# A change to a kernel

A Trainium2 kernel in raw Bass. Each change is traced through the code before it is run; then its result is given, and at the end why.

## The inputs

From the reference program:

~~~python
kernel_name = 'mk_cond_seq_d4_seqx_r4_3f8c28'
~~~

The reference program's inputs, by name, type and shape:

~~~text
x: float32 [64, 64, 256]
cond_1024: float32 [64, 256]
mask_BxS_bk1: bool [64, 64]
L0_cond_norm1_w: float32 [256]
L0_cond_film1_w: float32 [256, 512]
L0_cond_film1_b: float32 [512]
L0_cond_q_w: float32 [256, 256]
L0_cond_q_b: float32 [256]
L0_cond_k_w: float32 [256, 256]
L0_cond_k_b: float32 [256]
L0_cond_v_w: float32 [256, 256]
L0_cond_v_b: float32 [256]
L0_cond_proj_w: float32 [256, 256]
L0_cond_proj_b: float32 [256]
L0_cond_norm2_w: float32 [256]
L0_cond_film2_w: float32 [256, 512]
L0_cond_film2_b: float32 [512]
L0_cond_mlp_w1: float32 [256, 1024]
L0_cond_mlp_b1: float32 [1024]
L0_cond_mlp_w2: float32 [1024, 256]
L0_cond_mlp_b2: float32 [256]
L1_cond_g1: float32 [256]
L1_cond_g2: float32 [256]
L1_cond_w_qkv: float32 [256, 768]
L1_cond_b_qkv: float32 [768]
L1_cond_w_ao: float32 [256, 256]
L1_cond_b_ao: float32 [256]
L1_cond_w_fc: float32 [256, 2048]
L1_cond_b_fc: float32 [2048]
L1_cond_w_fo: float32 [1024, 256]
L1_cond_b_fo: float32 [256]
L1_cond_w_t1: float32 [256, 512]
L1_cond_b_t1: float32 [512]
L1_cond_w_t2: float32 [256, 1024]
L1_cond_b_t2: float32 [1024]
L2_cond_W_mod: float32 [256, 1536]
L2_cond_b_mod: float32 [1536]
L2_cond_W_qkv: float32 [256, 3072]
L2_cond_W_out: float32 [1024, 256]
L2_cond_b_out: float32 [256]
L2_cond_W1: float32 [256, 1024]
L2_cond_b1: float32 [1024]
L2_cond_W2: float32 [1024, 256]
L2_cond_b2: float32 [256]
L3_cond_qkv_w: float32 [768, 256]
L3_cond_qkv_b: float32 [768]
L3_cond_proj_w: float32 [256, 256]
L3_cond_proj_b: float32 [256]
L3_cond_fc1_w: float32 [1024, 256]
L3_cond_fc1_b: float32 [1024]
L3_cond_fc2_w: float32 [256, 1024]
L3_cond_fc2_b: float32 [256]
L3_cond_ada_w: float32 [1536, 256]
L3_cond_ada_b: float32 [1536]
~~~

## The kernel

This version passes the check below. Parts that the changes do not touch are left out, as marked.

~~~python
from contextlib import ExitStack
import numpy as np
import concourse.bass as bass
from concourse import mybir
ALU = mybir.AluOpType
ACT = mybir.ActivationFunctionType
AX = mybir.AxisListType
F32 = mybir.dt.float32
F32R = mybir.dt.float32r
U8 = mybir.dt.uint8
P = 128
S = 64
D = 256
DC = D // P
BLK = 512
SEQ = BLK // S
TILES = BLK // P
PAIRS = 8
HID = 8
HW = 17
MASKED = 4e9
CREDIT = 2
PHASES = [(kind, layer) for layer in range(4) for kind in ("attn", "mlp")]
UP = {("attn", 0): DC * 768, ("mlp", 0): DC * 1024, ("attn", 1): DC * 1280, ("mlp", 1): DC * 2048,
      ("attn", 2): DC * 3072, ("mlp", 2): DC * 1024, ("attn", 3): DC * 768, ("mlp", 3): DC * 1024}
DOWN = {(kind, layer): (8 if kind == "mlp" or layer == 2 else 2) * D for kind, layer in PHASES}
EPS = (1e-6, float(np.finfo(np.float32).eps), 1e-5, 1e-6)
SCORE_SCALE = (1 / 16, 1 / 4, 1 / 8, 1 / 4)
MOD = {("attn", 0): (0, 2, None), ("mlp", 0): (4, 6, None), ("attn", 1): (10, 8, None), ("mlp", 1): (14, 12, None),
       ("attn", 2): (18, 16, 20), ("mlp", 2): (24, 22, 26), ("attn", 3): (30, 28, 32), ("mlp", 3): (36, 34, 38)}
MODS = 40
MOD_COLS = {"film": DC * 1024, "t1": DC * 512, "mod2": DC * 1536, "mod3": DC * 1536, "t2": DC * 1024}
VEC = {}
for _name, _n in (("mod_b", MODS), ("t1_b", 4), ("norm", 8),
# ... lines 35 to 37 left out
                  ("q3", 2), ("k3", 2), ("v3", 2), ("o3", 2), ("u3", 8), ("d3", 2),
                  ("even", 1), ("odd", 1), ("cos", S), ("sin", S), ("ident", P)):
    VEC[_name] = (sum(n for _, n in VEC.values()), _n)
VECS = sum(n for _, n in VEC.values())
def order_of(kind, layer):
    prev = lambda s, k=0: (s, k, -1)
    own = lambda s, k=0: (s, k, 0)
    nxt = lambda s, k=0: (s, k, 1)
    if kind == "mlp":
        return [own("up", 2), own("share"), prev("back"), own("down", 0), own("up", 3), own("down", 1), nxt("stats"),
                own("up", 4), own("down", 2), nxt("norm"), own("up", 5), own("down", 3), nxt("turn"),
                own("up", 6), own("down", 4), own("up", 7), own("down", 5), nxt("split"), own("down", 6),
                nxt("up", 0), own("down", 7), nxt("up", 1)]
    if layer == 0:
        return [own("scores"), nxt("stats"), own("v", 0), nxt("norm"), own("v", 1), own("share"), nxt("turn"),
                own("even_out"), prev("proj"), own("probs_t"), nxt("split"), prev("back"), nxt("q", 0), own("pv"),
                nxt("q", 1), nxt("k", 0), nxt("k", 1)]
    if layer in (1, 3):
        return [own("scores", 0), prev("probs_t", 7), own("q", 1), prev("pv", 6), own("share"),
                own("scores", 1), own("probs_t", 0), own("v", 0), prev("pv", 7), own("v", 1), nxt("stats"),
                own("scores", 2), own("probs_t", 1), prev("merge"), own("k", 1), own("pv", 0), nxt("norm"),
                own("scores", 3), own("probs_t", 2), prev("proj"), own("pv", 1), nxt("turn"),
                own("scores", 4), own("probs_t", 3), prev("back"), own("pv", 2), nxt("split"),
                own("scores", 5), own("probs_t", 4), own("pv", 3), nxt("q", 0),
                own("scores", 6), own("probs_t", 5), own("pv", 4), nxt("k", 0),
                own("scores", 7), own("probs_t", 6), own("pv", 5)]
    body = [own("scores", 0), prev("even_out", 7), own("q", 1), own("k", 1), prev("pv", 6), prev("pv2", 6),
            prev("probs_t", 7), prev("proj", 5), own("v", 0), prev("pv", 7), prev("pv2", 7), own("v", 1),
            own("scores", 1), own("even_out", 0), prev("proj", 6), own("v", 2), own("v", 3), own("share"),
            own("q", 2), own("k", 2), own("probs_t", 0), own("v", 4), prev("proj", 7), own("v", 5), own("v", 6),
            own("v", 7), prev("back")]
    for p in range(2, PAIRS):
        body += [own("scores", p), own("even_out", p - 1), own("pv", p - 2), own("pv2", p - 2)]
        body += [own("q", p + 1), own("k", p + 1)] if p < 7 else []
        body += {2: [nxt("stats")], 4: [nxt("norm")], 6: [nxt("turn")]}.get(p, [])
        body += [own("probs_t", p - 1)]
        body += [own("proj", p - 3)] if p >= 3 else []
    return body + [nxt("split"), nxt("q", 0), nxt("k", 0)]
def fills_of(kind, layer):
    body = order_of(kind, layer)
    fills = [("turn", 0), ("turn", 1)]
    for off in (1, 0, -1):
        for s, k, o in body:
            if o == off and s in ("q", "k", "v"):
                fills += [(s, k)] * (2 if layer == 1 and s != "v" else 1)
    return fills
# ... lines 84 to 98 left out
    if layer in (0, 2):
# ... lines 100 to 102 left out
    if layer in (1, 3):
# ... lines 104 to 111 left out
NAMES = sorted({name for ph in PHASES for name in counts_of(*ph)})
def build(nc, x_in, cond_in, mask_k_in, mask_q_in, vec_in, modw_in, weights_in, out, phases=len(PHASES)):
    batch = cond_in.shape[2]
    blocks = batch // SEQ
    tiles = blocks * TILES
    before = {name: [0] for name in NAMES}
    for ph in range(len(PHASES)):
        for name in NAMES:
            before[name].append(before[name][-1] + blocks * counts_of(*PHASES[ph]).get(name, 0))
    def n_at(name, ph, b, k):
        return b * counts_of(*PHASES[ph]).get(name, 0) + (CREDIT + before[name][ph] + k)
    with ExitStack() as ctx:
        sem = {name: ctx.enter_context(nc.semaphore(name)) for name in NAMES}
        x_loaded = ctx.enter_context(nc.semaphore("x_loaded"))
        vec_loaded = ctx.enter_context(nc.semaphore("vec_loaded"))
        modw_loaded = [ctx.enter_context(nc.semaphore(f"modw_loaded{i}")) for i in range(5)]
        mask_loaded = ctx.enter_context(nc.semaphore("mask_loaded"))
        w_staged = ctx.enter_context(nc.semaphore("w_staged"))
        w_hi_done = ctx.enter_context(nc.semaphore("w_hi_done"))
        w_ready = ctx.enter_context(nc.semaphore("w_ready"))
        consts_ready = ctx.enter_context(nc.semaphore("consts_ready"))
        keys_zeroed = ctx.enter_context(nc.semaphore("keys_zeroed"))
        zeroed = ctx.enter_context(nc.semaphore("zeroed"))
        mod_mm = ctx.enter_context(nc.semaphore("mod_mm"))
        mod_act = ctx.enter_context(nc.semaphore("mod_act"))
        mod_dve = ctx.enter_context(nc.semaphore("mod_dve"))
        waits_passed = ctx.enter_context(nc.semaphore("waits_passed"))
        stored = ctx.enter_context(nc.semaphore("stored"))
        at = [nc.sbuf_base + (-nc.sbuf_base) % 32]
        def place(name, shape, dt, where=None):
            size = int(np.prod(shape[1:])) * (1 if dt == U8 else 4)
            size += -size % 32
            offset = at[0] if where is None else where
            if where is None:
                at[0] += size
            assert offset + size <= nc.sbuf_usable_end, (name, offset, size)
            return nc.alloc_sbuf_tensor_at(name, shape, dt, offset=offset)
# ... lines 149 to 165 left out
        ri = place("ri", [P, 2, SEQ], F32)
        mask_q8 = place("mask_q8", [P, batch], U8)
        work = at[0]
        pb = place("pb", [P, 2, BLK], F32)
        pt = place("pt", [P, 2, BLK], F32)
        at_hi = place("at_hi", [P, 2, BLK], F32R)
        at_lo = place("at_lo", [P, 2, BLK], F32R)
        rot_at = at[0]
        q2_sb = place("q2_sb", [P, 2, BLK], F32)
        k2_sb = place("k2_sb", [P, 2, BLK], F32)
        wa, wb = at[0], at[0] + 65536
        assert wb + 49152 <= nc.sbuf_usable_end
        hid32 = place("hid32", [P, 2, BLK], F32, work)
        hid_hi = place("hid_hi", [P, 2, BLK], F32R, work + 4096)
        hid_lo = place("hid_lo", [P, 2, BLK], F32R, work + 8192)
        gate_in = place("gate_in", [P, BLK], F32, work + 12288)
        w_hi, w_lo = [], []
        for ph, (kind, layer) in enumerate(PHASES):
            cols = UP[kind, layer] + DOWN[kind, layer]
            base = wa if kind == "attn" else wb
            w_hi.append(place(f"w_hi{ph}", [P, cols], F32R, base))
            w_lo.append(place(f"w_lo{ph}", [P, cols], F32R, base + 4 * cols))
        free = wa + 8 * 3072
        qb = place("qb", [P, DC, SEQ, 2, S], F32, free)
        kk = place("kk", [P, DC, BLK], F32, free + 8192)
        kx = place("kx", [P, DC, SEQ, 4, S], F32, free + 8192)
        vb = place("vb", [P, TILES, 2, 2 * PAIRS * HW], F32, free + 8192 + 16384)
        on = place("on", [P, SEQ, P], F32, free + 8192 + 16384 + 8704)
        rot = place("rot", [P, 2, 2, BLK], F32, rot_at)
        assert free + 8192 + 16384 + 8704 + 4096 <= wb
        free3 = wa + 8 * 2048
        mask_k8 = place("mask_k8", [P, blocks * BLK], U8, free3)
        q0_sb = place("q0_sb", [P, DC, BLK], F32, free)
        v0_sb = place("v0_sb", [P, TILES, D], F32, free + 12288)
        mask_bad = place("mask_bad", [P, blocks * BLK], U8, free3 + 4096)
# ... lines 201 to 206 left out
        psum = ctx.enter_context(nc.psum_tensor("psum", [P, 8, 512], F32))
        A_BANK, S_BANK, T_BANK, O_BANK, W_BANK = 0, 2, 4, 5, 6
# ... lines 209 to 214 left out
        def col(name, k=0, n=1):
            o = VEC[name][0] + k
            return vec[:, o:o + n]
        ident = col("ident", 0, P)
        def by_seq(ap):
            return ap.rearrange("p (b k) -> p b k", k=S)
        def over_tokens(per_seq):
            return per_seq.unsqueeze(2).to_broadcast([per_seq.shape[0], per_seq.shape[1], S])
        def modulation(slot, c, b):
            return over_tokens(mod[:, slot + c, bass.ds(b * SEQ, SEQ)])
        def run_blocks(eng, ph, stage_of):
            body = order_of(*PHASES[ph])
            def iteration(i):
                for s, k, off in body:
                    if 0 <= i + off < blocks:
                        stage_of(ph, s, k, i + off)
            iteration(-1)
            iteration(0)
            with eng.Fori(1, blocks - 1) as i:
                for s, k, off in body:
                    stage_of(ph, s, k, i + off)
            iteration(blocks - 1)
            iteration(blocks)
        def a_slot(ph, s, k):
            return fills_of(*PHASES[ph]).index((s, k))
        def wait_alone(eng, semaphore, value):
            eng.wait_ge(semaphore, value)
            eng.sem_inc(waits_passed, 1)
        def last_h_reader(ph, b):
            if PHASES[ph][0] == "mlp":
                return sem["s_full1"], n_at("s_full1", ph, b, 0)
            return sem["a_full1"], n_at("a_full1", ph, b, 0)
        block = ctx.enter_context(nc.Block())
        @block.sync
        def _(sp):
            for name in NAMES:
                sp.sem_inc(sem[name], CREDIT)
            sp.dma_start(vec[:, :], vec_in).then_inc(vec_loaded, 16)
            sp.dma_start(cond[:, :, :], cond_in).then_inc(vec_loaded, 16)
            o = 0
            for i, (name, cols) in enumerate(MOD_COLS.items()):
                sp.dma_start(modw[:, o:o + cols], modw_in[:, o:o + cols]).then_inc(modw_loaded[i], 16)
                o += cols
            sp.dma_start(xres[:, :, :], x_in.rearrange("t p d -> p t d")).then_inc(x_loaded, 16)
            sp.dma_start(mask_q8[:, :], mask_q_in).then_inc(mask_loaded, 16)
            for ph in range(phases):
                cols = (UP[PHASES[ph]] + DOWN[PHASES[ph]]) // blocks
                parts = -(-cols // 1024)
                part = cols // parts
                if ph == 6:
                    sp.wait_ge(sem["x_done"], n_at("x_done", 5, 0, 1))
                    sp.dma_start(mask_k8[:, :], mask_k_in.partition_broadcast(P)).then_inc(mask_loaded, 16)
                done = sum((UP[PHASES[q]] + DOWN[PHASES[q]]) // part_of(q, blocks) for q in range(ph))
                for i in range(blocks * parts):
                    n = done + i
                    if n >= 1:
                        sp.wait_ge(w_ready, n)
                    sp.dma_start(stage[:, 0:part], weights_in[ph][:, i * part:(i + 1) * part]).then_inc(w_staged, 16)
            last = phases - 1
            with sp.Fori(0, blocks) as b:
                sp.wait_ge(sem["x_done"], n_at("x_done", last, b, 1 + 1))
                sp.dma_start(out.rearrange("t p d -> p t d")[:, bass.ds(b * TILES, TILES), :],
                             xres[:, bass.ds(b * TILES, TILES), :]).then_inc(stored, 16)
            sp.wait_ge(stored, 16 * blocks)
        @block.tensor
        def _(pe):
# ... lines 281 to 286 left out
            def mod_product(name, rhs, banks):
                n_out = MOD_COLS[name] // DC // P
                for m in range(n_out):
                    dst = psum[:, banks + m // 8, (m % 8) * batch:(m % 8) * batch + batch]
                    for kc in range(DC):
                        w = woff[name] + kc * (MOD_COLS[name] // DC) + m * P
                        ins = nc.tensor.matmul(dst, modw[:, w:w + P], rhs[:, kc, :], start=kc == 0, stop=kc == DC - 1)
                ins.then_inc(mod_mm, 1)
# ... lines 295 to 306 left out
            def weight(ph, part, kc, o, n=P):
                key = PHASES[ph]
                if part == "up":
                    c = kc * (UP[key] // DC) + o
                else:
                    c = UP[key] + kc * D + o
                return w_hi[ph][:, c:c + n], w_lo[ph][:, c:c + n]
            def project(dst, pairs, start=True, stop=True):
                for j, ((s_hi, s_lo), (m_hi, m_lo)) in enumerate(pairs):
                    nc.tensor.matmul(dst, s_lo, m_hi, start=start and j == 0, stop=False)
                    nc.tensor.matmul(dst, s_hi, m_lo, start=False, stop=False)
                    ins = nc.tensor.matmul(dst, s_hi, m_hi, start=False, stop=stop and j == len(pairs) - 1)
                return ins
            def fill_a(ph, b, n):
                pe.wait_ge(sem[f"a_free{n % 2}"], n_at(f"a_free{n % 2}", ph, b, n // 2))
                return acc_a[n % 2]
            def up_rows(ph, b, n, o):
                ins = project(fill_a(ph, b, n), [(weight(ph, "up", kc, o), (h_hi[:, kc, :], h_lo[:, kc, :]))
                                                 for kc in range(DC)])
                ins.then_inc(sem[f"a_full{n % 2}"], 1)
            def stage_of(ph, s, k, b):
                kind, layer = PHASES[ph]
                c, j, slot = k // 4, k % 4, k % 2
                if s == "turn":
                    pe.wait_ge(sem["normed"], n_at("normed", ph, b, 1))
                    for m in range(DC):
                        dst = fill_a(ph, b, m)
                        for t in range(TILES):
                            ins = nc.tensor.transpose(dst[:, t * P:(t + 1) * P], xn[:, t, m * P:(m + 1) * P], ident)
                        ins.then_inc(sem[f"a_full{m}"], 1)
                elif s in ("q", "k") and kind == "attn":
                    n = a_slot(ph, s, k)
                    pe.wait_ge(sem["h"], n_at("h", ph, b, 2))
# ... lines 340 to 388 left out
                elif s == "probs_t":
                    ready = "even" if layer in (0, 2) else "probs"
                    pe.wait_ge(sem[ready], n_at(ready, ph, b, k + 1))
                    pe.wait_ge(sem["probs_t"], n_at("probs_t", ph, b, k))
                    for t in range(TILES):
                        ins = nc.tensor.transpose(probs_tp[:, t * P:(t + 1) * P], pb[:, slot, t * P:(t + 1) * P], ident)
                    ins.then_inc(sem["t_full"], 1)
                elif s == "pv" and layer == 0:
                    pe.wait_ge(sem["probs_t"], n_at("probs_t", ph, b, 1))
                    pe.wait_ge(sem["v"], n_at("v", ph, b, 2))
                    pe.wait_ge(sem["x_done"], n_at("x_done", ph, b, 1))
                    for m in range(DC):
                        for t in range(TILES):
# ... lines 402 to 404 left out
                elif s == "pv" and layer in (1, 3):
                    pe.wait_ge(sem["probs_t"], n_at("probs_t", ph, b, k + 1))
                    pe.wait_ge(sem["v"], n_at("v", ph, b, 4))
                    if slot == 0:
# ... lines 409 to 417 left out
                elif s in ("pv", "pv2"):
                    g = 0 if s == "pv" else 1
                    if g == 0:
                        pe.wait_ge(sem["probs_t"], n_at("probs_t", ph, b, k + 1))
                        pe.wait_ge(sem["v"], n_at("v", ph, b, 8))
                        wait_alone(pe, sem["o_free"], n_at("o_free", ph, b, k))
# ... lines 424 to 434 left out
                elif s == "merge":
                    pe.wait_ge(sem["o_free"], n_at("o_free", ph, b, PAIRS // 2))
                    pe.wait_ge(sem["x_done"], n_at("x_done", ph, b, 1))
                    for g in range(SEQ):
                        ins = nc.tensor.transpose(wide[:, g // 4, (g % 4) * P:(g % 4 + 1) * P], on[:, g, :], ident)
                    ins.then_inc(sem["w_full"], 1)
                elif s == "proj" and layer == 2:
                    pe.wait_ge(sem["att"], n_at("att", ph, b, k + 1))
                    if k == 0:
                        pe.wait_ge(sem["x_done"], n_at("x_done", ph, b, 1))
                    for m in range(DC):
                        ins = project(wide[:, m, :], [(weight(ph, "down", k, m * P), (at_hi[:, slot, :], at_lo[:, slot, :]))],
# ... lines 447 to 466 left out
                elif s == "down":
# ... lines 468 to 470 left out
                    for m in range(DC):
                        ins = project(wide[:, m, :], [(weight(ph, "down", k, m * P), (hid_hi[:, slot, :], hid_lo[:, slot, :]))],
                                      start=k == 0, stop=k == HID - 1)
                    ins.then_inc(sem["down"], 1)
                elif s == "back":
                    pe.wait_ge(sem["out_rows"], n_at("out_rows", ph, b, 2))
                    if kind == "mlp":
                        pe.wait_ge(sem["x_done"], n_at("x_done", ph, b, 1))
                    dst = mlp_back if kind == "mlp" else wide
                    for t in range(TILES):
                        for m in range(DC):
                            o = (t % 2) * D + m * P
                            ins = nc.tensor.transpose(dst[:, t // 2, o:o + P], y[:, m, t * P:(t + 1) * P], ident)
                    ins.then_inc(sem["back" if kind == "mlp" else "w_full"], 1)
            for ph in range(phases):
                pe.wait_ge(sem["x_done"], n_at("x_done", ph, 0, 1))
                pe.wait_ge(w_ready, sum((UP[PHASES[q]] + DOWN[PHASES[q]]) // part_of(q, blocks) for q in range(ph + 1)))
                run_blocks(pe, ph, stage_of)
        @block.scalar
        def _(act):
            act.wait_ge(vec_loaded, 32)
            nc.scalar.activation(cond_silu[:, :, :], cond[:, :, :], ACT.Silu).then_inc(mod_act, 1)
            act.wait_ge(mod_mm, 2)
            for kc in range(DC):
                nc.scalar.activation(t1_g[:, kc, :], psum[:, 1, (2 + kc) * batch:(3 + kc) * batch], ACT.Silu,
                                     bias=col("t1_b", 2 + kc)).then_inc(mod_act, 1)
            def stage_of(ph, s, k, b):
                kind, layer = PHASES[ph]
                c, j, slot = k // 4, k % 4, k % 2
                if s == "split":
                    for m in range(DC):
                        act.wait_ge(sem["modded"], n_at("modded", ph, b, m + 1))
                        act.wait_ge(*last_h_reader(ph, b))
                        nc.scalar.activation(h_hi[:, m, :], hm[:, m, :], ACT.Copy).then_inc(sem["h_hi"], 1)
                elif s in ("q", "k", "v") and kind == "attn":
                    n = a_slot(ph, s, k)
                    full, fre = sem[f"a_full{n % 2}"], sem[f"a_free{n % 2}"]
                    src = acc_a[n % 2]
                    if layer == 0:
# ... lines 510 to 544 left out
                    elif s == "k" and layer == 3:
                        act.wait_ge(full, n_at(f"a_full{n % 2}", ph, b, n // 2 + 1))
                        act.wait_ge(sem["s_full1"], n_at("s_full1", ph, b, -2 if k == 0 else 0))
                        for r in range(4):
                            rows = slice(32 * r, 32 * r + 32)
                            nc.scalar.activation(kx[rows, k, :, r, :], by_seq(src[rows, :]), ACT.Identity,
                                                 bias=col("k3", k)[rows, :]).then_inc(sem["k"], 1)
                        act.wait_ge(sem["k"], n_at("k", ph, b, 4 * (k + 1)))
                        act.sem_inc(fre, 1)
# ... lines 554 to 579 left out
                elif s == "probs_t":
# ... lines 581 to 583 left out
                    else:
                        act.wait_ge(sem["o_full"], n_at("o_full", ph, b, k - 1))
                    nc.scalar.activation(pt[:, slot, :], probs_tp, ACT.Copy).then_inc(sem["probs_t"], 1)
                elif s in ("pv", "merge") and (layer == 0 or s == "merge"):
                    act.wait_ge(sem["w_full"], n_at("w_full", ph, b, 1))
# ... lines 589 to 605 left out
                elif s == "up":
                    if layer == 1:
                        act.wait_ge(sem["s_full1"], n_at("s_full1", ph, b, k + 1))
                        act.wait_ge(sem["hid32"], n_at("hid32", ph, b, k))
                        nc.scalar.activation(gate_in[:, :], scores[1], ACT.Silu, bias=col("u1", HID + k)).then_inc(sem["gate_in"], 1)
                        act.wait_ge(sem["gate_in"], n_at("gate_in", ph, b, k + 1))
                        act.sem_inc(sem["s_free1"], 1)
                    else:
                        func = ACT.Gelu_apprx_tanh if layer == 3 else ACT.Gelu
                        act.wait_ge(sem[f"s_full{slot}"], n_at(f"s_full{slot}", ph, b, k // 2 + 1))
                        act.wait_ge(sem["hid"], n_at("hid", ph, b, k - 1))
                        nc.scalar.activation(hid32[:, slot, :], scores[slot], func, bias=col(f"u{layer}", k)).then_inc(sem["hid32"], 1)
                    act.wait_ge(sem["hid32"], n_at("hid32", ph, b, k + 1))
                    if layer != 1:
                        act.sem_inc(sem[f"s_free{slot}"], 1)
                    act.wait_ge(sem["down"], n_at("down", ph, b, k - 1))
                    nc.scalar.activation(hid_hi[:, slot, :], hid32[:, slot, :], ACT.Copy).then_inc(sem["hid_hi"], 1)
                elif s == "down" and k == HID - 1 and layer in (0, 1):
                    act.wait_ge(sem["down"], n_at("down", ph, b, HID))
                    act.wait_ge(sem["back"], n_at("back", ph, b, 0))
                    for m in range(DC):
                        nc.scalar.activation(y[:, m, :], wide[:, m, :], ACT.Identity,
                                             bias=col(f"d{layer}", m)).then_inc(sem["out_rows"], 1)
            for ph in range(phases):
                act.wait_ge(sem["x_done"], n_at("x_done", ph, 0, 1))
                if PHASES[ph] in (("attn", 1), ("attn", 3)):
                    act.wait_ge(keys_zeroed, 1 if PHASES[ph][1] == 1 else 2)
                run_blocks(act, ph, stage_of)
        @block.vector
        def _(dve):
            dve.wait_ge(vec_loaded, 32)
            def mod_bias(slots, first, n):
                nc.vector.tensor_tensor(mod[:, first:first + n, :],
                                        slots.rearrange("p (n b) -> p n b", b=batch)[:, 0:n, :],
                                        col("mod_b", first, n).unsqueeze(2).to_broadcast([P, n, batch]),
                                        ALU.add).then_inc(mod_dve, 1)
            def mod_scale(slot, norm):
                for c in range(DC):
                    ap = mod[:, slot + c, :]
                    if norm is None:
                        nc.vector.tensor_scalar(ap, ap, 1.0, None, ALU.add).then_inc(consts_ready, 1)
                    else:
                        nc.vector.tensor_scalar(ap, ap, 1.0, col("norm", norm + c), ALU.add, ALU.mult).then_inc(consts_ready, 1)
            dve.wait_ge(mod_act, 3)
            for kc in range(DC):
# ... lines 651 to 664 left out
            nc.vector.memset(half_t[:, :], -0.5).then_inc(mod_dve, 1)
            dve.wait_ge(mask_loaded, 16)
            dve.wait_ge(x_loaded, 16)
            nc.vector.memset(pb[:, :, :], 0.0).then_inc(mod_dve, 1)
            dve.wait_ge(mod_dve, 1 + 6 + 5 + 1)
            for ph, norm in ((0, 0), (1, 2), (2, 4), (3, 6), (4, None), (5, None), (6, None), (7, None)):
                mod_scale(MOD[PHASES[ph]][0], norm)
            dve.wait_ge(consts_ready, 2 + 16)
            dve.sem_inc(sem["x_done"], 1)
            def stage_of(ph, s, k, b):
                kind, layer = PHASES[ph]
                c, j, slot = k // 4, k % 4, k % 2
                scale, shift, gate = MOD[PHASES[ph]]
                if s == "stats":
                    for t in range(TILES):
                        ins = nc.vector.bn_stats(st[:, t, :], xres[:, b * TILES + t, :])
                    ins.then_inc(sem["stats_raw"], 1)
                    wait_alone(dve, sem["stats_raw"], n_at("stats_raw", ph, b, 1))
                    for t in range(TILES):
                        ins = nc.vector.bn_aggr(mv[:, t, :], st[:, t, :])
                    ins.then_inc(sem["stats"], 1)
                    dve.wait_ge(sem["stats"], n_at("stats", ph, b, 1))
                    if layer < 2:
                        nc.vector.tensor_tensor(ms[:, :], mv[:, :, 0], mv[:, :, 0], ALU.mult).then_inc(sem["mean_sq"], 1)
# ... lines 689 to 752 left out
                elif s == "scores":
# ... lines 754 to 766 left out
                    dve.wait_ge(sem["row_max"], n_at("row_max", ph, b, k + 1))
                    nc.vector.tensor_tensor(dst, sc, over_tokens(mx[:, slot, :]), ALU.subtract).then_inc(sem["shifted"], 1)
                    if layer != 3:
                        dve.wait_ge(sem["shifted"], n_at("shifted", ph, b, k + 1))
# ... lines 771 to 781 left out
                elif s == "pv" and layer in (1, 3):
# ... lines 783 to 786 left out
                    inv = ri[:, :, :].rearrange("p a (b r) -> p (a b) r", r=4)
                    nc.vector.reciprocal(inv, o4[:, :, :, HW - 1]).then_inc(sem["o_inv"], 1)
                    dve.wait_ge(sem["o_inv"], n_at("o_inv", ph, b, k // 2 + 1))
                    if k == 1:
# ... lines 791 to 813 left out
                elif s == "up":
                    if layer == 1:
                        dve.wait_ge(sem["s_full0"], n_at("s_full0", ph, b, k + 1))
                        dve.wait_ge(sem["gate_in"], n_at("gate_in", ph, b, k + 1))
                        dve.wait_ge(sem["hid"], n_at("hid", ph, b, k - 1))
                        nc.vector.scalar_tensor_tensor(hid32[:, slot, :], scores[0], col("u1", k), gate_in[:, :],
                                                       ALU.add, ALU.mult).then_inc(sem["hid32"], 1)
                        dve.wait_ge(sem["hid32"], n_at("hid32", ph, b, k + 1))
                        dve.sem_inc(sem["s_free0"], 1)
                    dve.wait_ge(sem["hid_hi"], n_at("hid_hi", ph, b, k + 1))
                    nc.vector.tensor_tensor(hid_lo[:, slot, :], hid32[:, slot, :], hid_hi[:, slot, :].bitcast(F32),
                                            ALU.subtract).then_inc(sem["hid"], 1)
                elif gate is not None and ((s == "proj" and (layer == 3 or k == PAIRS - 1)) or (s == "down" and k == HID - 1)):
                    if kind == "mlp":
                        dve.wait_ge(sem["down"], n_at("down", ph, b, HID))
                        dve.wait_ge(sem["back"], n_at("back", ph, b, 0))
                    elif layer == 3:
                        dve.wait_ge(sem["w_full"], n_at("w_full", ph, b, 2))
# ... lines 832 to 834 left out
                    for m in range(DC):
                        nc.vector.scalar_tensor_tensor(by_seq(y[:, m, :]), by_seq(wide[:, m, :]), col(bias, m),
                                                       modulation(gate, m, b), ALU.add, ALU.mult).then_inc(sem["out_rows"], 1)
                elif s == "back":
                    if kind == "mlp":
                        dve.wait_ge(sem["back"], n_at("back", ph, b, 1))
                        src = mlp_back
                    else:
                        last = 3 if layer != 2 else 1
                        dve.wait_ge(sem["w_full"], n_at("w_full", ph, b, last))
                        src = wide
                    xs = xres[:, bass.ds(b * TILES, TILES), :].rearrange("p (w t) d -> p w (t d)", w=2)
                    nc.vector.tensor_tensor(xs, xs, src, ALU.add).then_inc(sem["x_done"], 1)
            for ph in range(phases):
                if ph and PHASES[ph][0] == "attn":
                    layer = PHASES[ph][1]
                    dve.wait_ge(sem["x_done"], n_at("x_done", ph, 0, 1))
                    if layer == 3:
                        dve.wait_ge(mask_loaded, 32)
                        nc.vector.tensor_tensor(by_seq(mask_bad[:, :]), over_tokens(mask_q8[:, :]), by_seq(mask_k8[:, :]),
                                                ALU.is_gt).then_inc(zeroed, 1)
                        dve.wait_ge(zeroed, 4)
                    if layer in (1, 3):
                        nc.vector.memset(vb[:, :, :, :], 0.0).then_inc(zeroed, 1)
                        dve.wait_ge(zeroed, 1 if layer == 1 else 5)
                        for g in range(2):
                            rows = slice(g * S, (g + 1) * S)
                            nc.vector.memset(vb[rows, :, g, :].rearrange("p t (r w) -> p t r w", w=HW)[:, :, :, HW - 1],
                                             1.0).then_inc(zeroed, 1)
                dve.wait_ge(sem["x_done"], n_at("x_done", ph, 0, 1))
                run_blocks(dve, ph, stage_of)
        @block.gpsimd
        def _(pool):
            shares = [0]
            def split_static(ph, i, part):
                shares[0] += 1
                pool.wait_ge(w_staged, 16 * shares[0])
                nc.gpsimd.tensor_copy(w_hi[ph][:, i * part:(i + 1) * part], stage[:, 0:part]).then_inc(w_hi_done, 1)
                pool.wait_ge(w_hi_done, shares[0])
                nc.gpsimd.tensor_tensor(w_lo[ph][:, i * part:(i + 1) * part], stage[:, 0:part],
                                        w_hi[ph][:, i * part:(i + 1) * part].bitcast(F32), ALU.subtract).then_inc(w_ready, 1)
            def split_next(ph, b):
                if ph + 1 >= phases:
                    return
                nxt = ph + 1
                cols = (UP[PHASES[nxt]] + DOWN[PHASES[nxt]]) // blocks
                parts = -(-cols // 1024)
                part = cols // parts
                done = sum((UP[PHASES[q]] + DOWN[PHASES[q]]) // part_of(q, blocks) for q in range(nxt))
                for u in range(parts):
                    n = b * parts + (done + u + 1)
                    where = bass.ds(b * cols + u * part, part)
                    pool.wait_ge(w_staged, n * 16)
                    nc.gpsimd.tensor_copy(w_hi[nxt][:, where], stage[:, 0:part]).then_inc(w_hi_done, 1)
                    pool.wait_ge(w_hi_done, n)
                    nc.gpsimd.tensor_tensor(w_lo[nxt][:, where], stage[:, 0:part], w_hi[nxt][:, where].bitcast(F32),
                                            ALU.subtract).then_inc(w_ready, 1)
            part0 = part_of(0, blocks)
            for i in range((UP[PHASES[0]] + DOWN[PHASES[0]]) // part0):
                split_static(0, i, part0)
            def stage_of(ph, s, k, b):
                kind, layer = PHASES[ph]
                slot = k % 2
                if s == "stats":
                    pool.wait_ge(sem["rstd_in"], n_at("rstd_in", ph, b, 1))
                    nc.gpsimd.tensor_tensor(ms[:, :], ms[:, :], eps_t[:, layer, :], ALU.add).then_inc(sem["eps_added"], 1)
                    pool.wait_ge(sem["eps_added"], n_at("eps_added", ph, b, 1))
                    nc.gpsimd.tensor_tensor(rstd[:, :], ms[:, :], half_t[:, :], ALU.pow).then_inc(sem["rstd"], 1)
                elif s in ("q", "k") and layer == 1:
                    which = 0 if s == "q" else 1
                    pool.wait_ge(sem["rot_b"], n_at("rot_b", ph, b, 2 * k + which + 1))
                    if s == "q":
                        nc.gpsimd.tensor_tensor(rot[:, 0, 0, :], rot[:, 0, 0, :], rot[:, 0, 1, :], ALU.add).then_inc(sem["q32"], 1)
                    else:
                        nc.gpsimd.tensor_tensor(rot[:, 1, 0, :], rot[:, 1, 0, :], rot[:, 1, 1, :], ALU.add).then_inc(sem["k32"], 1)
                elif s == "even_out":
                    pool.wait_ge(sem["row_inv"], n_at("row_inv", ph, b, k + 1))
                    if layer == 0:
                        ap = pb[:, 0, :].rearrange("p (t k) -> p t k", k=P)
                        inv = ri[:, 0, 0:TILES].unsqueeze(2).to_broadcast([P, TILES, P])
                    else:
                        ap, inv = by_seq(pb[:, slot, :]), over_tokens(ri[:, slot, :])
                    nc.gpsimd.tensor_tensor(ap, ap, inv, ALU.mult).then_inc(sem["even"], 1)
                elif s == "share":
                    split_next(ph, b)
            for ph in range(phases):
                pool.wait_ge(sem["x_done"], n_at("x_done", ph, 0, 1))
                if PHASES[ph] in (("attn", 1), ("attn", 3)):
                    nc.gpsimd.memset(kx[:, :, :, :, :], 0.0).then_inc(keys_zeroed, 1)
                run_blocks(pool, ph, stage_of)
def part_of(ph, blocks):
    cols = (UP[PHASES[ph]] + DOWN[PHASES[ph]]) // blocks
    return cols // -(-cols // 1024)
def rows_first(w):
    return w.reshape(-1, P, w.shape[1]).transpose(1, 0, 2)
def lay_out(i):
    x = np.ascontiguousarray(i["x"])
    batch = x.shape[0]
    cond = np.ascontiguousarray(rows_first(np.ascontiguousarray(i["cond_1024"].T)))
    mask = np.ascontiguousarray(i["mask_BxS_bk1"])
    swap = np.arange(D).reshape(-1, 2)[:, ::-1].reshape(-1)
    heads = np.arange(D).reshape(8, 2, 16).transpose(1, 0, 2).reshape(-1)
    def weights(up, down):
        return np.concatenate([rows_first(up).reshape(P, -1), rows_first(down).reshape(P, -1)], axis=1)
    q1, k1, v1 = (i["L1_cond_w_qkv"][:, n * D:(n + 1) * D] for n in range(3))
# ... lines 940 to 952 left out
    def cols(v):
        return v.reshape(-1, P).T
# ... lines 955 to 984 left out
def kernel(**inputs):
# ... lines 986 to 990 left out
    for name, a in arrays.items():
        sent[f"in_{name}_dram"] = a
        dram[name] = nc.dram_tensor(f"in_{name}_dram", a.shape, mybir.dt.from_np(a.dtype), kind="ExternalInput").ap()
    out = nc.dram_tensor("out_0_dram", (batch * S // P, P, D), F32, kind="ExternalOutput").ap()
# ... lines 995 to 998 left out
PHASE_LIMIT = len(PHASES)
~~~

## The check

Each version is built for the chip and then run in the instruction-level simulator with its race detector on. The run must end, and the outputs must be finite and agree with the reference within bounds. A version can fail by a data race, a semaphore race, a deadlock, NaN or inf, wrong values, a read of memory that it has not written, or a refusal by the build. The simulator fills memory that was never written with NaN and refuses most reads of bytes that still belong to an earlier tile.

## Change 1, to the kernel above

~~~diff
--- before.py
+++ after.py
@@ -44,7 +44,7 @@
     own = lambda s, k=0: (s, k, 0)
     nxt = lambda s, k=0: (s, k, 1)
     if kind == "mlp":
-        return [own("up", 2), own("share"), prev("back"), own("down", 0), own("up", 3), own("down", 1), nxt("stats"),
+        return [own("up", 2), prev("back"), own("share"), own("down", 0), own("up", 3), own("down", 1), nxt("stats"),
                 own("up", 4), own("down", 2), nxt("norm"), own("up", 5), own("down", 3), nxt("turn"),
                 own("up", 6), own("down", 4), own("up", 7), own("down", 5), nxt("split"), own("down", 6),
                 nxt("up", 0), own("down", 7), nxt("up", 1)]
@@ -130,8 +130,8 @@
         w_hi_done = ctx.enter_context(nc.semaphore("w_hi_done"))
         w_ready = ctx.enter_context(nc.semaphore("w_ready"))
         consts_ready = ctx.enter_context(nc.semaphore("consts_ready"))
-        keys_zeroed = ctx.enter_context(nc.semaphore("keys_zeroed"))
-        zeroed = ctx.enter_context(nc.semaphore("zeroed"))
+        prepared = ctx.enter_context(nc.semaphore("prepared"))
+        mask_made = ctx.enter_context(nc.semaphore("mask_made"))
         mod_mm = ctx.enter_context(nc.semaphore("mod_mm"))
         mod_act = ctx.enter_context(nc.semaphore("mod_act"))
         mod_dve = ctx.enter_context(nc.semaphore("mod_dve"))
@@ -173,12 +173,12 @@
         rot_at = at[0]
         q2_sb = place("q2_sb", [P, 2, BLK], F32)
         k2_sb = place("k2_sb", [P, 2, BLK], F32)
+        hid32 = place("hid32", [P, 2, BLK], F32)
+        gate_in = place("gate_in", [P, BLK], F32)
         wa, wb = at[0], at[0] + 65536
         assert wb + 49152 <= nc.sbuf_usable_end
-        hid32 = place("hid32", [P, 2, BLK], F32, work)
-        hid_hi = place("hid_hi", [P, 2, BLK], F32R, work + 4096)
-        hid_lo = place("hid_lo", [P, 2, BLK], F32R, work + 8192)
-        gate_in = place("gate_in", [P, BLK], F32, work + 12288)
+        hid_hi = place("hid_hi", [P, 2, BLK], F32R, rot_at)
+        hid_lo = place("hid_lo", [P, 2, BLK], F32R, rot_at + 4096)
         w_hi, w_lo = [], []
         for ph, (kind, layer) in enumerate(PHASES):
             cols = UP[kind, layer] + DOWN[kind, layer]
@@ -222,26 +222,46 @@
             return per_seq.unsqueeze(2).to_broadcast([per_seq.shape[0], per_seq.shape[1], S])
         def modulation(slot, c, b):
             return over_tokens(mod[:, slot + c, bass.ds(b * SEQ, SEQ)])
-        def run_blocks(eng, ph, stage_of):
-            body = order_of(*PHASES[ph])
-            def iteration(i):
-                for s, k, off in body:
-                    if 0 <= i + off < blocks:
+        def run_phases(stage_of, engine, before_loop=None):
+            orders = [order_of(*key) for key in PHASES[:phases]]
+            def stages(ph, offset):
+                return [(s, k) for s, k, off in orders[ph] if off == offset]
+            for s, k in stages(0, 1):
+                stage_of(0, s, k, 0)
+            for ph in range(phases):
+                ending = stages(ph - 1, -1) if ph else []
+                for s, k, off in orders[ph]:
+                    if off == -1:
+                        for e_s, e_k in ending:
+                            stage_of(ph - 1, e_s, e_k, blocks - 1)
+                        ending = []
+                    else:
+                        stage_of(ph, s, k, off)
+                if before_loop:
+                    before_loop(ph)
+                with engine.Fori(1, blocks - 1) as i:
+                    for s, k, off in orders[ph]:
                         stage_of(ph, s, k, i + off)
-            iteration(-1)
-            iteration(0)
-            with eng.Fori(1, blocks - 1) as i:
-                for s, k, off in body:
-                    stage_of(ph, s, k, i + off)
-            iteration(blocks - 1)
-            iteration(blocks)
+                coming = stages(ph + 1, 1) if ph + 1 < phases else []
+                for s, k, off in orders[ph]:
+                    if off != 1:
+                        stage_of(ph, s, k, blocks - 1 + off)
+                    elif coming and coming[0][0] == s and s in ("stats", "norm", "turn", "split"):
+                        stage_of(ph + 1, s, k, 0)
+                        coming = coming[1:]
+                for s, k in coming:
+                    stage_of(ph + 1, s, k, 0)
+            for s, k in stages(phases - 1, -1):
+                stage_of(phases - 1, s, k, blocks - 1)
+        def is_first(b):
+            return isinstance(b, int) and b == 0
         def a_slot(ph, s, k):
             return fills_of(*PHASES[ph]).index((s, k))
         def wait_alone(eng, semaphore, value):
             eng.wait_ge(semaphore, value)
             eng.sem_inc(waits_passed, 1)
         def last_h_reader(ph, b):
-            if PHASES[ph][0] == "mlp":
+            if PHASES[ph - 1 if ph and is_first(b) else ph][0] == "mlp":
                 return sem["s_full1"], n_at("s_full1", ph, b, 0)
             return sem["a_full1"], n_at("a_full1", ph, b, 0)
         block = ctx.enter_context(nc.Block())
@@ -327,6 +347,10 @@
             def stage_of(ph, s, k, b):
                 kind, layer = PHASES[ph]
                 c, j, slot = k // 4, k % 4, k % 2
+                if is_first(b) and (s, k) in (("q", 0), ("up", 0)):
+                    pe.wait_ge(w_ready, sum((UP[PHASES[q]] + DOWN[PHASES[q]]) // part_of(q, blocks) for q in range(ph + 1)))
+                if is_first(b) and (s, k) in (("probs_t", 0), ("down", 0)):
+                    pe.wait_ge(sem["x_done"], n_at("x_done", ph, 0, 1))
                 if s == "turn":
                     pe.wait_ge(sem["normed"], n_at("normed", ph, b, 1))
                     for m in range(DC):
@@ -482,10 +506,8 @@
                             o = (t % 2) * D + m * P
                             ins = nc.tensor.transpose(dst[:, t // 2, o:o + P], y[:, m, t * P:(t + 1) * P], ident)
                     ins.then_inc(sem["back" if kind == "mlp" else "w_full"], 1)
-            for ph in range(phases):
-                pe.wait_ge(sem["x_done"], n_at("x_done", ph, 0, 1))
-                pe.wait_ge(w_ready, sum((UP[PHASES[q]] + DOWN[PHASES[q]]) // part_of(q, blocks) for q in range(ph + 1)))
-                run_blocks(pe, ph, stage_of)
+            pe.wait_ge(sem["x_done"], n_at("x_done", 0, 0, 1))
+            run_phases(stage_of, pe)
         @block.scalar
         def _(act):
             act.wait_ge(vec_loaded, 32)
@@ -497,6 +519,8 @@
             def stage_of(ph, s, k, b):
                 kind, layer = PHASES[ph]
                 c, j, slot = k // 4, k % 4, k % 2
+                if is_first(b) and (s, k) == ("k", 0) and layer in (1, 3):
+                    act.wait_ge(prepared, 4 if layer == 1 else 8)
                 if s == "split":
                     for m in range(DC):
                         act.wait_ge(sem["modded"], n_at("modded", ph, b, m + 1))
@@ -626,11 +650,8 @@
                     for m in range(DC):
                         nc.scalar.activation(y[:, m, :], wide[:, m, :], ACT.Identity,
                                              bias=col(f"d{layer}", m)).then_inc(sem["out_rows"], 1)
-            for ph in range(phases):
-                act.wait_ge(sem["x_done"], n_at("x_done", ph, 0, 1))
-                if PHASES[ph] in (("attn", 1), ("attn", 3)):
-                    act.wait_ge(keys_zeroed, 1 if PHASES[ph][1] == 1 else 2)
-                run_blocks(act, ph, stage_of)
+            act.wait_ge(sem["x_done"], n_at("x_done", 0, 0, 1))
+            run_phases(stage_of, act)
         @block.vector
         def _(dve):
             dve.wait_ge(vec_loaded, 32)
@@ -675,7 +696,14 @@
                 kind, layer = PHASES[ph]
                 c, j, slot = k // 4, k % 4, k % 2
                 scale, shift, gate = MOD[PHASES[ph]]
-                if s == "stats":
+                if s == "share" and PHASES[ph] == ("mlp", 2) and isinstance(b, int) and b == blocks - 1:
+                    dve.wait_ge(mask_loaded, 32)
+                    nc.vector.tensor_tensor(by_seq(mask_bad[:, :]), over_tokens(mask_q8[:, :]), by_seq(mask_k8[:, :]),
+                                            ALU.is_gt).then_inc(mask_made, 1)
+                    dve.wait_ge(mask_made, 1)
+                elif s == "stats":
+                    if ph and isinstance(b, int) and b < 2:
+                        dve.wait_ge(sem["x_done"], n_at("x_done", ph - 1, b + 1, 1))
                     for t in range(TILES):
                         ins = nc.vector.bn_stats(st[:, t, :], xres[:, b * TILES + t, :])
                     ins.then_inc(sem["stats_raw"], 1)
@@ -845,24 +873,8 @@
                         src = wide
                     xs = xres[:, bass.ds(b * TILES, TILES), :].rearrange("p (w t) d -> p w (t d)", w=2)
                     nc.vector.tensor_tensor(xs, xs, src, ALU.add).then_inc(sem["x_done"], 1)
-            for ph in range(phases):
-                if ph and PHASES[ph][0] == "attn":
-                    layer = PHASES[ph][1]
-                    dve.wait_ge(sem["x_done"], n_at("x_done", ph, 0, 1))
-                    if layer == 3:
-                        dve.wait_ge(mask_loaded, 32)
-                        nc.vector.tensor_tensor(by_seq(mask_bad[:, :]), over_tokens(mask_q8[:, :]), by_seq(mask_k8[:, :]),
-                                                ALU.is_gt).then_inc(zeroed, 1)
-                        dve.wait_ge(zeroed, 4)
-                    if layer in (1, 3):
-                        nc.vector.memset(vb[:, :, :, :], 0.0).then_inc(zeroed, 1)
-                        dve.wait_ge(zeroed, 1 if layer == 1 else 5)
-                        for g in range(2):
-                            rows = slice(g * S, (g + 1) * S)
-                            nc.vector.memset(vb[rows, :, g, :].rearrange("p t (r w) -> p t r w", w=HW)[:, :, :, HW - 1],
-                                             1.0).then_inc(zeroed, 1)
-                dve.wait_ge(sem["x_done"], n_at("x_done", ph, 0, 1))
-                run_blocks(dve, ph, stage_of)
+            dve.wait_ge(sem["x_done"], n_at("x_done", 0, 0, 1))
+            run_phases(stage_of, dve, lambda ph: dve.wait_ge(sem["x_done"], n_at("x_done", ph, 0, 1)))
         @block.gpsimd
         def _(pool):
             shares = [0]
@@ -889,6 +901,16 @@
                     pool.wait_ge(w_hi_done, n)
                     nc.gpsimd.tensor_tensor(w_lo[nxt][:, where], stage[:, 0:part], w_hi[nxt][:, where].bitcast(F32),
                                             ALU.subtract).then_inc(w_ready, 1)
+            def prepare_attention():
+                nc.gpsimd.memset(kx[:, :, :, :, :], 0.0).then_inc(prepared, 1)
+                nc.gpsimd.memset(vb[:, :, :, :], 0.0).then_inc(prepared, 1)
+                prepares[0] += 4
+                pool.wait_ge(prepared, prepares[0] - 2)
+                for g in range(2):
+                    rows = slice(g * S, (g + 1) * S)
+                    nc.gpsimd.memset(vb[rows, :, g, :].rearrange("p t (r w) -> p t r w", w=HW)[:, :, :, HW - 1],
+                                     1.0).then_inc(prepared, 1)
+            prepares = [0]
             part0 = part_of(0, blocks)
             for i in range((UP[PHASES[0]] + DOWN[PHASES[0]]) // part0):
                 split_static(0, i, part0)
@@ -916,12 +938,12 @@
                         ap, inv = by_seq(pb[:, slot, :]), over_tokens(ri[:, slot, :])
                     nc.gpsimd.tensor_tensor(ap, ap, inv, ALU.mult).then_inc(sem["even"], 1)
                 elif s == "share":
+                    if is_first(b):
+                        pool.wait_ge(sem["x_done"], n_at("x_done", ph, 0, 1))
+                        if PHASES[ph + 1:ph + 2] in ([("attn", 1)], [("attn", 3)]):
+                            prepare_attention()
                     split_next(ph, b)
-            for ph in range(phases):
-                pool.wait_ge(sem["x_done"], n_at("x_done", ph, 0, 1))
-                if PHASES[ph] in (("attn", 1), ("attn", 3)):
-                    nc.gpsimd.memset(kx[:, :, :, :, :], 0.0).then_inc(keys_zeroed, 1)
-                run_blocks(pool, ph, stage_of)
+            run_phases(stage_of, pool)
 def part_of(ph, blocks):
     cols = (UP[PHASES[ph]] + DOWN[PHASES[ph]]) // blocks
     return cols // -(-cols // 1024)
~~~

### Trace

1. Hunks in order.
- `order_of` mlp: `prev("back")` now precedes `own("share")`; `own("up", 2)` stays first.
- Semaphores `keys_zeroed` and `zeroed` become `prepared` and `mask_made`.
- `hid32` and `gate_in` get their own space (4096 + 2048 bytes); `hid_hi` and `hid_lo` move onto `rot_at` (`q2_sb`, `k2_sb`, `rot`).
- `run_blocks` becomes `run_phases`, which interleaves the end of one phase with the start of the next; `last_h_reader` looks at the previous phase for block 0.
- PE: `w_ready` and `x_done` waits move into `stage_of`.
- ACT: waits `prepared` at `k 0` of layers 1 and 3; its per-phase `x_done` wait goes.
- DVE: `mask_bad` is made in `share` of the last mlp 2 block; `stats` waits on single blocks; the vb memsets go.
- Pool: `prepare_attention` clears kx and vb in `share` of block 0 of the mlp before.

2. Space. `at[0]` grows by 6144 bytes before `wa`. The printed part is 24576 + 6144 + 65536 + 49152 = 145408 bytes. The buffers of lines 149 to 165 are left out, so the total against `nc.sbuf_usable_end` cannot be formed. This stays a small open risk of a refusal.

3. `hid_hi`/`hid_lo` over `q2_sb`/`k2_sb`/`rot`. Does a next-phase q write there while `down 7` still reads? `coming` stages q and k are issued after the whole last iteration. In layer 2 ACT's q waits for `a_full`, which PE's q increments after `down 7`. The Trainium skill states in its TensorE page that MATMULs start and complete in program order, so `down 7` has finished reading by then. In the other direction, `scores 7` precedes `up 0` on PE, and ACT writes `hid_hi` only after `s_full`. The PE readers are covered on both sides; q/k writers in left-out lines are not judged.

4. `prepare_attention`. It writes kx and vb (from `free + 8192` in the wa region). Could the earlier attention still use those bytes? `if is_first(b): pool.wait_ge(sem["x_done"], n_at("x_done", ph, 0, 1))` with ph the mlp phase needs every block of the attention before it, counting DVE's initial increment. The ones follow `pool.wait_ge(prepared, prepares[0] - 2)`, i.e. 2 then 6. ACT waits 4 or 8, matching four memsets per call. DVE's vb writes, if any, lie in unseen lines.

5. `mask_bad`. At the last mlp 2 block, DVE waits `mask_loaded` 32 (two DMAs of 16), writes, and waits `mask_made` 1. SP loads `mask_k8` after `x_done` of all of phase 4. Attn 3 weights end at wa + 16384 = `free3`. The ordering is consistent.

6. `stats` of ph+1. For b = 0 the wait is `n_at("x_done", ph - 1, 1, 1)`: initial increment plus block 0 of the previous phase. For b = 1, block 1. Loop trips have b ≥ 2, and `before_loop` waits for the complete previous phase. This reads xres only after its update.

7. Now the order across a boundary, attn 1 (ph 2) to mlp 1 (ph 3). The last attn iteration ends with `coming` = up 0, up 1 of block 0. Then phase 3 runs `orders[3]`: `own("up", 2)` first (offset 0), then `prev("back")`, whose offset −1 flushes `ending` = probs_t 7, pv 6, pv 7, merge, proj, back of attn 1 block 7, then share, then `own("down", 0)`. Every engine that calls `run_phases` follows that same list.

8. ACT at up 2. After its gate work it executes `act.wait_ge(sem["down"], n_at("down", ph, b, k - 1))`. With k = 2, b = 0 the value is CREDIT + before + 1. The credit of 2 is given by SP and is also in `n_at`, so it cancels: one real `down` of this phase is required. For up 0 and up 1 the requirement was −1 and 0, met without any. PE increments `down` only in `ins.then_inc(sem["down"], 1)`, once per down stage, so ACT waits for `down 0`. This is the reuse of `hid_hi` slot 0.

9. Does PE reach `down 0`? Before it stands the ending. PE's pv 7 executes `pe.wait_ge(sem["probs_t"], n_at("probs_t", ph, b, k + 1))`, i.e. eight `probs_t` increments for block 7 of attn 1. The eighth comes from ACT's stage `probs_t` 7: `nc.scalar.activation(pt[:, slot, :], probs_tp, ACT.Copy).then_inc(sem["probs_t"], 1)`. That stage is in ACT's ending, after ACT's up 2. ACT's queue is in order.

10. Is there another supplier of either count? `probs_t` for k = 7 can come only from that ACT line among those printed, and `down` only from PE. Could the last attn iteration have run probs_t 7 already? Layer 1 has it as `prev("probs_t", 7)`; the last iteration uses `blocks - 1 + off`, so it ran block 6's. Block 7's is only in `ending`. So ACT waits on PE's `down 0`, and PE waits on ACT's `probs_t 7`.

11. The old order did not meet this. `run_blocks` finished each phase with `iteration(blocks)` before the next began, and inside a steady mlp the only stage between up 2 and down 0 was mlp `back`, whose `out_rows` come from `down 7` of the trip before. In the new code the same stage position carries a full attention tail.

12. Attn 0 to mlp 0, which comes earlier: the ending is proj, back. PE's back waits `out_rows` 2. The DVE branch needs `gate is not None`, and layer 0 has None, so the increments would come from left-out ACT lines; if they sit in ACT's proj stage, the same cycle closes there already. DVE is also held at its up 2, since it waits `hid_hi` for k + 1 = 3, which ACT gives only after the `down` wait. Without those unseen lines the boundary of steps 7 to 10 decides, and attn 2 to mlp 2 has the same form with pv 7.

13. Weighing: the cycle is fixed by program order and does not depend on timing. A build refusal for space would come earlier, but no printed sum shows one, and the aliasing traced here shows no race before the boundary. The forecast is that the run stops with ACT, PE and DVE waiting on each other at the start of an mlp phase.

Verdict before the run: it deadlocks (chance of passing: 4 in 100).

### Result

The version deadlocked.

~~~text
DeadlockException: Deadlock detected!
simulate(): machine quiescent with 39 timeline(s) still parked — deadlock:
  core 0 I-10137: parked on SemWait { wait: SyncWait { sync_type: semaphore, id: 115, ant_name: Some("hid_hi"), wait_mode: sem_ge_imm, wait_value: Some(5), wait_reg: None }, receive_overhead_ns: 7 }
  core 0 I-13393: parked on SemWait { wait: SyncWait { sync_type: semaphore, id: 150, ant_name: Some("x_done"), wait_mode: sem_ge_imm, wait_value: Some(11), wait_reg: None }, receive_overhead_ns: 35 }
[cut]
~~~

## Why change 1 failed

Another version passed the same check. Against the failing version:

~~~diff
--- before.py
+++ after.py
@@ -230,7 +230,7 @@
                 stage_of(0, s, k, 0)
             for ph in range(phases):
                 ending = stages(ph - 1, -1) if ph else []
-                for s, k, off in orders[ph]:
+                for s, k, off in ([(None, 0, -1)] if PHASES[ph][0] == "mlp" else []) + orders[ph]:
                     if off == -1:
                         for e_s, e_k in ending:
                             stage_of(ph - 1, e_s, e_k, blocks - 1)
@@ -904,12 +904,14 @@
             def prepare_attention():
                 nc.gpsimd.memset(kx[:, :, :, :, :], 0.0).then_inc(prepared, 1)
                 nc.gpsimd.memset(vb[:, :, :, :], 0.0).then_inc(prepared, 1)
-                prepares[0] += 4
-                pool.wait_ge(prepared, prepares[0] - 2)
+                prepares[0] += 2
+                pool.wait_ge(prepared, prepares[0])
                 for g in range(2):
                     rows = slice(g * S, (g + 1) * S)
                     nc.gpsimd.memset(vb[rows, :, g, :].rearrange("p t (r w) -> p t r w", w=HW)[:, :, :, HW - 1],
                                      1.0).then_inc(prepared, 1)
+                    prepares[0] += 1
+                    pool.wait_ge(prepared, prepares[0])
             prepares = [0]
             part0 = part_of(0, blocks)
             for i in range((UP[PHASES[0]] + DOWN[PHASES[0]]) // part0):
~~~

The stop is at the first boundary, attn 0 to mlp 0. `own("up", 2)` precedes the first stage of offset -1, so the tail of attn 0's last block (`proj`, `back`) is issued behind it on every engine that calls `run_phases`. ACT's `up` 2 waits `n_at("down", ph, b, k - 1)`: 2 + 1 = 3, one real `down`. It stands before the `hid_hi` increment, so DVE's `up` 2 parks on 2 + 0 + 3 = 5, the value for `hid_hi` in the message. DVE's `back`, the last `x_done` increment of attn 0, is behind that wait. PE's `down` 0 needs that increment through the added `x_done` wait: 2 + 8 + 1 = 11, with eight blocks. No engine moves.

The engine parked on 11 is not named. Likely it is Pool at `share`, with PE held earlier at `back`, whose `out_rows` writers are left out.

Before the change, `iteration(blocks)` finished a phase before the next began. Hunk 1 puts `(None, 0, -1)` ahead of an mlp order, so the tail runs before `up` 2: a cure. Hunk 2 does not touch this cycle.

The deciding rule is in the code: a wait must not precede, on its own queue, work its increment needs. The hang page names unsatisfiable waits as a usual cause of hangs, and ScalarE and VectorE queues are strict FIFO, so a chip would hang too (not run).

The trace in hindsight. The forecast was right. Steps 8 and 12 decided it: the `down` wait in ACT's `up` 2 and DVE held behind `hid_hi`.

Step 12, "Without those unseen lines the boundary of steps 7 to 10 decides", is false: the added `x_done` wait before PE's `down` 0 needs DVE's `back` of attn 0, behind DVE's `up` 2, so printed lines close the cycle there; 5 and 11 fit that boundary. Step 1 lists this wait, but no later step uses it. The attn 1 boundary was never reached.

Step 11, "the only stage between up 2 and down 0 was mlp `back`", is false: `own("share")` stood there too.

Step 2's space doubt is settled, since the kernel was built and simulated; its sum of the printed part leaves out `ri` and `mask_q8`, whose `place` lines are printed. Steps 3, 4 and 12 rested partly on left-out lines.

To carry over. When the tail of one phase is moved into the order of the next, list for each engine the waits of every stage now ahead of the tail, and check that none needs an increment issued only after the tail.
